# A change to a kernel

A Trainium2 kernel in raw Bass. Each change is traced through the code before it is run; then its result is given, and at the end why.

## The inputs

From the reference program:

~~~python
kernel_name = 'mk_gnn_ffn_d2_gnn_r8_2f459b'
~~~

The reference program's inputs, by name, type and shape:

~~~text
x: float32 [6250, 256]
src: int32 [200000]
dst: int32 [200000]
L0_gnn_W: float32 [256, 256]
L0_gnn_attn_l: float32 [4, 64]
L0_gnn_attn_r: float32 [4, 64]
L0_gnn_bias: float32 [256]
L0_ffn_gate_w: float32 [256, 8]
L0_ffn_gate_b: float32 [8]
L0_ffn_w1: float32 [8, 256, 1024]
L0_ffn_b1: float32 [8, 1024]
L0_ffn_w2: float32 [8, 1024, 256]
L0_ffn_b2: float32 [8, 256]
L1_gnn_W0: float32 [256, 256]
L1_gnn_b0: float32 [256]
L1_gnn_g0: float32 [256]
L1_gnn_bt0: float32 [256]
L1_gnn_W1: float32 [256, 256]
L1_gnn_b1: float32 [256]
L1_gnn_g1: float32 [256]
L1_gnn_bt1: float32 [256]
L1_ffn_Wr: float32 [256, 8]
L1_ffn_br: float32 [8]
L1_ffn_ln_g: float32 [8, 256]
L1_ffn_ln_b: float32 [8, 256]
L1_ffn_W1: float32 [8, 256, 1024]
L1_ffn_b1: float32 [8, 1024]
L1_ffn_W2: float32 [8, 1024, 256]
L1_ffn_b2: float32 [8, 256]
~~~

## The kernel

This version passes the check below. Parts that the changes do not touch are left out, as marked.

~~~python
import math
from contextlib import ExitStack
import numpy as np
import concourse.bass as bass
from concourse import mybir
F32 = mybir.dt.float32
I32 = mybir.dt.int32
BF16 = mybir.dt.bfloat16
F16 = mybir.dt.float16
ALU = mybir.AluOpType
ACT = mybir.ActivationFunctionType
AX_X = mybir.AxisListType.X
RMAX = bass.bass_isa.ReduceOp.max
P = 128
D = 256
KC = D // P
N = 6250
NT = math.ceil(N / P)
LAST = N - (NT - 1) * P
TB = 7
NG = NT // TB
AHEAD = 4
TURN = (0, 1, 2, 0, 1, 2, 1)
HEADS = 4
HD = D // HEADS
E = 200000
# ... lines 27 to 29 left out
UN = 8
# ... lines 31 to 39 left out
AW = 264
GW = D + HEADS
MW = GW + 1
NE = 8
FF = 1024
FC = FF // P
CAP = math.ceil(1.25 * N / NE)
# ... lines 47 to 51 left out
RT0 = math.ceil(CAP / P)
RT1 = NT
# ... lines 54 to 57 left out
ARENA = 30720
VB = 2048
NVB = NBP * EB // VB
VT = math.ceil((N + (E - 1) // VB) / P)
# ... lines 62 to 68 left out
UW = 4
# ... lines 70 to 85 left out
def wait(eng, sem, value):
    if isinstance(value, int) and value <= 0:
        return
    eng.wait_ge(sem, value)
# ... lines 90 to 93 left out
class Chain:
    def __init__(self, eng, sem):
        self.eng, self.sem, self.n = eng, sem, 0
    def __call__(self, ins):
        self.n += 1
        ins.then_inc(self.sem, 1)
        self.eng.wait_ge(self.sem, self.n)
def build(nc, x, src, dst, g0_w, g0_al, g0_ar, g0_bias, f0_gw, f0_gb, f0_w1, f0_b1, f0_w2, f0_b2,
# ... lines 102 to 109 left out
    x_kept = nc.dram_tensor("x_kept", [(NT + 1) * P, D], F32).ap()
# ... lines 111 to 113 left out
    def rows(a, lo, hi):
        return a[lo * P:hi * P, :].rearrange("(t p) d -> p t d", p=P)
    with ExitStack() as ctx:
# ... lines 117 to 120 left out
        def sem(name):
            taken.append(nc.alloc_semaphore(name=name))
            return taken[-1]
# ... lines 124 to 128 left out
        psum = [psum_all[:, i * 512:(i + 1) * 512] for i in range(8)]
        xres = sb("xres", [P, NT, D])
        xflat = xres[:, :, :].rearrange("p t d -> p (t d)")
        arena = sb("arena", [P, ARENA])
# ... lines 133 to 137 left out
        acc = acc_flat.rearrange("p (t d) -> p t d", t=NT)
# ... lines 139 to 147 left out
        bias_bc = room(D)
# ... lines 149 to 155 left out
        W2W = NE * FC * D
        w2_sb = arena[:, 0:W2W].rearrange("p (e c d) -> p e c d", e=NE, c=FC)
# ... lines 158 to 169 left out
        x_back = arena[:, 0:NT * D].rearrange("p (t d) -> p t d", t=NT)
# ... lines 171 to 175 left out
        y_ring = rings[:, 0:TB * D].rearrange("p (t d) -> p t d", t=TB)
        yt_ring = sb("yt_ring", [P, 3, D])
        stage_flat = rings[:, TB * D:]
        stage = stage_flat.rearrange("p (t d) -> p t d", t=TB)
# ... lines 180 to 193 left out
        bn_g = room(D)
        bn_b = room(D)
        centre, total, squares = (rings[:, n * D:(n + 1) * D] for n in range(3))
        own_row = rings[:, 3 * D:5 * D].rearrange("p (u d) -> p u d", u=2)
        square = rings[:, 5 * D:7 * D].rearrange("p (u d) -> p u d", u=2)
        stats = sb("stats", [P, NT, 6])
        lnt = sb("lnt", [P, 6, NT])
        mean, rstd, nmr = lnt[:, 0, :], lnt[:, 1, :], lnt[:, 2, :]
        dis = sb("dis", [P, NT])
        small = sb("small", [P, 64])
        eps = sb("eps", [P, 1])
        tile_one = sb("tile_one", [P, 1])
        valid = sb("valid", [P, NT])
        gate_w = sb("gate_w", [P, KC, NE])
        gate_b = sb("gate_b", [P, NE])
        iota_e = sb("iota_e", [P, NE])
        slot = sb("slot", [P, 4, NT], I32)
# ... lines 211 to 225 left out
            return NKEPT + len(LIVE) * i + LIVE.index(u)
        def cols(a, c):
# ... lines 228 to 234 stand in the diff
                link = Chain(pool, k_c)
                link(pool.memset(idx_ring[:, 0:4], 0))
# ... lines 237 to 259 left out
            def _(sp):
# ... lines 261 to 267 left out
                done = 0
                while done < rowsp:
                    n = min(P, rowsp - done)
                    lo = E + 4 * done
# ... lines 272 to 276 left out
        q_in, q_c, q_pe, q_g, q_t, q_o, q_v, q_z, q_zero = (sem(n) for n in
            ("q_in", "q_c", "q_pe", "q_g", "q_t", "q_o", "q_v", "q_z", "q_zero"))
        HB = NBP // 2
        def count_plan():
            at = [0]
            def tmp(width):
                at[0] += width
                return arena[:, at[0] - width:at[0]]
# ... lines 285 to 287 left out
            both = tmp(VT * P // 2)
# ... lines 289 to 333 left out
            in_, c_, v_, pe_, g_ = (sem("count_" + n) for n in ("in", "c", "v", "pe", "g"))
# ... lines 335 to 342 left out
            def count_dve(dve):
# ... lines 344 to 371 left out
                    mark["ind"] = link.n
                    dve.wait_ge(pe_, 2)
# ... lines 374 to 379 stand in the diff
                    link(dve.tensor_scalar(cidx, ccol, float(NCH - 1), None, ALU.min))
                    mark["cidx"] = link.n
# ... lines 382 to 396 left out
                    for g in range(WG):
                        lo = (g * P + UW - 1) // UW
# ... lines 399 to 569 left out
                    sem(tag + "_" + n) for n in ("oh", "t", "ht", "b", "z", "w", "m", "a", "acc", "c", "one", "low"))
# ... lines 571 to 626 left out
                        def weights(i, u):
                            z = zt[:, u % RB, :, 0:4]
                            act.wait_ge(s_z, UN * i + u + 1)
                            act.activation(z, z, ACT.Relu, scale=-1.0).then_inc(s_low, 1)
                            act.wait_ge(s_low, UN * i + u + 1)
                            act.activation(msg[:, u % RB, :, D:GW], z, ACT.Exp, scale=-1.0).then_inc(s_w, 1)
# ... lines 633 to 749 left out
                    def _(dve):
                        cook_dve(dve)
                        fill_dve(dve)
                        walk_dve(dve)
                    @block.gpsimd
                    def _(pool):
                        fetch_edges(pool)
                    @block.sync
                    def _(sp):
                        keep_sp(sp)
                        walk_sp(sp)
                    @block.tensor
                    def _(pe):
                        cook_pe(pe)
                        fill_pe(pe)
                        walk_pe(pe)
                    @block.scalar
                    def _(act):
                        fill_act(act)
                        walk_act(act)
# ... lines 770 to 794 left out
        zcuts = [(lo, min(TB * D, zspan - lo)) for lo in range(0, zspan, TB * D)]
        zero_to = expert_flat[0:P * zspan].rearrange("(p c) -> p c", p=P)
        count_sp, count_rows, count_dve, count_pe, fetch_pairs, attend_and_count = count_plan()
        with nc.Block() as block:
# ... lines 799 to 884 left out
            def _(pe):
# ... lines 886 to 900 left out
                for k in range(PCH):
                    for a in range(2):
                        for j in range(2):
                            n = (2 * k + a) * 2 + j
                            if n >= 8:
# ... lines 906 to 912 stand in the diff
                if sync:
                    @block.sync
                    def _(sp):
# ... lines 916 to 926 stand in the diff
                    link(dve.tensor_scalar(mean, t_a, 0.5, None, ALU.mult))
                    link(dve.tensor_tensor(t_a, me, mo, ALU.subtract))
                    link(dve.scalar_tensor_tensor(out=t_b, in0=t_a, scalar=0.25, in1=t_a, op0=ALU.mult, op1=ALU.mult))
                    link(dve.tensor_tensor(t_a, ve, vo, ALU.add))
# ... lines 931 to 937 left out
                def _(act):
                    act.wait_ge(s_v, 6)
                    act.activation(t_a, var, ACT.Sqrt, bias=eps[:, 0:1]).then_inc(s_sq, 1)
        def project(tag, width, w_sb, rows_of, evac, load, n_load, before=None, n_before=0, store=None, gather=None):
            s = {n: sem(tag + "_" + n) for n in ("w", "y", "t", "yt", "f", "e", "b", "q", "h", "n")}
            s["out"] = [sem(f"{tag}_out{u}") for u in range(TB)]
            with nc.Block() as block:
                @block.sync
                def _(sp):
                    load(sp, s["w"])
                    if store:
                        rolled(sp, NG, lambda i: [store(sp, s, i, u) for u in range(TB)])
                        for u in range(TB):
                            sp.wait_ge(s["out"][u], 16 * NG)
                if gather:
                    @block.gpsimd
                    def _(pool):
                        gather(pool)
# ... lines 956 to 967 left out
                def _(act):
                    rows = rows_of.get("act")
# ... lines 970 to 972 left out
                    def transposed(i, u):
                        k = i * TB + u
                        act.wait_ge(s["t"], k + 1)
                        wait(act, s["f"], k - 1)
                        act.copy(yt_ring[:, TURN[u], :], psum[TURN[u]][:, 0:D]).then_inc(s["yt"], 1)
# ... lines 978 to 996 left out
                def _(dve):
                    rows = rows_of.get("dve")
                    if before:
                        before(dve, s)
                    def transposed(i, u):
                        k = i * TB + u
                        dve.wait_ge(s["t"], k + 1)
                        wait(dve, s["f"], k - 1)
                        dve.tensor_copy(yt_ring[:, TURN[u], :], psum[TURN[u]][:, 0:D]).then_inc(s["yt"], 1)
# ... lines 1006 to 1054 left out
        def dense_walk(tag, bias, g, bt, wipe):
            a_in, o_pe, o_v, o_r, o_c, o_acc, o_blank, o_wiped, o_k, o_d, o_s, o_sq, o_first, o_mean, o_clear = (
                sem(tag + "_" + n) for n in ("bias", "pe", "v", "r", "c", "acc", "blank", "wiped",
                                             "k", "d", "s", "sq", "first", "mean", "clear"))
# ... lines 1059 to 1070 left out
            with nc.Block() as block:
# ... lines 1072 to 1118 left out
                def _(act):
                    def body(i):
                        for u in range(2):
                            t = 2 * i + u
                            act.wait_ge(o_pe, t + 1)
                            wait(act, o_r, t - 1)
                            act.copy(seen[:, u, :], psum[u][:, 0:D]).then_inc(o_v, 1)
                            if not (isinstance(t, int) and t == 0):
                                act.wait_ge(o_d, t)
                                wait(act, o_s, t - 2)
                                act.activation(square[:, 1 - u, :], xflat[:, bass.ds((t - 1) * D, D)],
                                               ACT.Square).then_inc(o_sq, 1)
                    steps(act, body)
                @block.vector
                def _(dve):
# ... lines 1134 to 1175 left out
                    def two(i):
# ... lines 1177 to 1187 left out
        def own_peaks():
# ... lines 1189 to 1196 left out
            with nc.Block() as block:
                @block.sync
                def _(sp):
                    with sp.If(is_wide(sp)):
                        sp.dma_start(src_sb, src_cols).then_inc(f_in, 16)
                        sp.dma_start(dst_sb, dst_cols).then_inc(f_in, 16)
                @block.gpsimd
                def _(pool):
                    with pool.If(is_wide(pool)):
                        with pool.Fori(0, PAIRS) as n:
                            pool.wait_ge(f_v, ops * n + 2)
                            pool.sem_inc(f_go, 1)
                            for j in range(2):
                                pool.indirect_dma_start(out=got[:, 0, j, 0:AW], out_offset=None, in_=table0,
                                                        in_offset=bass.IndirectOffsetOnAxis(
                                                            ap=idx_ring[:, j:j + 1], axis=0)).then_inc(f_g, 16)
                @block.vector
                def _(dve):
                    def pair(n, own_, t):
                        at = [1]
                        def link(ins):
                            ins.then_inc(f_v, 1)
                            at[0] += 1
                            dve.wait_ge(f_v, ops * n + at[0])
# ... lines 1221 to 1252 left out
                def _(pe):
                    with pe.If(is_wide(pe)):
                        with pe.Fori(0, PAIRS) as n:
                            pe.wait_ge(f_v, ops * n + 4 + 2 * HEADS)
                            for j in range(2):
# ... lines 1258 to 1264 stand in the diff
                sp.dma_start(attn[:, a, :], v.rearrange("h d -> (h d)").partition_broadcast(P)).then_inc(s, 16)
        def build_gat(dve, s):
            dve.wait_ge(s["w"], 48)
            link = Chain(dve, s["b"])
# ... lines 1269 to 1274 left out
        def gat_out_act(act, s, i, u):
# ... lines 1276 to 1279 left out
            act.copy(stage[:, u, 0:GW], psum[3 + TURN[u]][:, 0:GW]).then_inc(s["e"], 1)
        def gat_out_dve(dve, s, i, u):
            k = i * TB + u
            xs = xflat[:, bass.ds(k * D, D)]
            dve.tensor_tensor(xs, xs, y_ring[:, u, :], ALU.add).then_inc(s["h"], 1)
            dve.wait_ge(s["e"], k + 1)
            dve.tensor_copy(el_flat[:, bass.ds(k * HEADS, HEADS)], stage[:, u, D:GW]).then_inc(s["b"], 1)
            dve.tensor_scalar(stage[:, u, GW:AW], stage[:, u, D:GW], 0.2, None, ALU.mult).then_inc(s["q"], 1)
        def gat_store(sp, s, i, u):
            k = i * TB + u
            sp.wait_ge(s["q"], k + 1)
            sp.dma_start(table0[bass.ds(k * P, P), :], stage[:, u, :]).then_inc(s["out"][u], 16)
# ... lines 1292 to 1302 left out
            def _(pool):
                pool.wait_ge(m_v, 3)
                pool.partition_all_reduce(small[:, 8:16], small[:, 0:8], P, RMAX).then_inc(m_p, 1)
                pool.wait_ge(m_p, 1)
            @block.vector
            def _(dve):
                link = Chain(dve, m_v)
                by_head = el_all.rearrange("p t n -> p n t")
                link(dve.tensor_reduce(small[:, 0:4], by_head, AX_X, ALU.max))
                link(dve.tensor_reduce(small[:, 4:8], by_head, AX_X, ALU.min))
                link(dve.tensor_scalar(small[:, 4:8], small[:, 4:8], -1.0, None, ALU.mult))
                dve.wait_ge(m_p, 1)
                link(dve.tensor_tensor(small[:, 16:20], small[:, 8:12], small[:, 12:16], ALU.add))
                link(dve.tensor_reduce(small[:, 20:21], small[:, 16:20], AX_X, ALU.max))
                link(dve.tensor_scalar(wide[:, :], small[0:1, 20:21], SPAN, None, ALU.is_gt))
                link(dve.tensor_copy(peak, small[:, 8:12].unsqueeze(1).broadcast_to([P, NT, HEADS])))
        own_peaks()
        b_v = sem("b_v")
        with nc.Block() as block:
            @block.vector
            def _(dve):
                link = Chain(dve, b_v)
                er, low = er_u[:, :, 0:4], er_u[:, :, 4:8]
                link(dve.tensor_tensor(el_all, er, peak, ALU.add))
                link(dve.scalar_tensor_tensor(out=peak, in0=el_all, scalar=0.2, in1=el_all,
                                              op0=ALU.mult, op1=ALU.max))
                link(dve.scalar_tensor_tensor(out=low, in0=er, scalar=0.2, in1=peak, op0=ALU.mult, op1=ALU.subtract))
                link(dve.tensor_tensor(er, er, peak, ALU.subtract))
                for k in range(3):
                    link(dve.tensor_copy(er_parts[:, :, k, :], er_u[:, :, :]))
                    if k < 2:
                        link(dve.tensor_tensor(er_u[:, :, :], er_u[:, :, :], er_parts[:, :, k, :], ALU.subtract))
# ... lines 1335 to 1391 stand in the diff
                "p (r k t d) -> p r k t d", r=depth, k=choices, t=TB)
            W = TB * NE
            at = [0]
            def tmp(width):
                at[0] += width
                return stage_flat[:, at[0] - width:at[0]]
            def grid():
                return tmp(W).rearrange("p (t e) -> p t e", e=NE)
            probs, hit, place, within, t0 = (grid() for _ in range(5))
            chosen = tmp(W // 2).bitcast(BF16).rearrange("p (t e) -> p t e", e=NE)
            oh = [grid() for _ in range(choices)]
            top = [tmp(TB) for _ in range(choices)]
            red, red2, m = tmp(TB), tmp(TB), tmp(TB)
            iota_m, origin, limit, base, num, tiles_of_e, ends, start, gap = (tmp(NE) for _ in range(9))
# ... lines 1406 to 1411 stand in the diff
                return a.unsqueeze(2).broadcast_to([P, TB, NE])
            def over_t(a):
                return a.unsqueeze(1).broadcast_to([P, TB, NE])
# ... lines 1415 to 1420 left out
            with nc.Block() as block:
                @block.sync
# ... lines 1423 to 1433 stand in the diff
                def _(act):
                    def gate_in(t):
                        g, u = divmod(t, TB)
                        if choices == 1:
                            if u == 0:
# ... lines 1439 to 1444 stand in the diff
                        wait(act, s_out[g % depth], 16 * choices * TB * (g // depth))
                        for k in range(choices):
                            for u in range(TB):
# ... lines 1448 to 1468 stand in the diff
                    def turn(t):
                        g, u = divmod(t, TB)
                        pe.wait_ge(s_y, t + 1)
                        wait(pe, s_yt, t - 2)
                        for c in range(KC):
                            last = pe.transpose(cols(psum[t % 3], c), cols(gate_rows(g, u), c), ident[:, :])
                        last.then_inc(s_t, 1)
                    def product(t):
                        g, u = divmod(t, TB)
                        pe.wait_ge(s_yt, t + 1)
                        wait(pe, s_hit, 2 * (g - 2) + 1)
# ... lines 1480 to 1482 left out
                        last.then_inc(s_f, 1)
                    def counted(g):
                        pe.wait_ge(s_hit, 2 * g + 2)
# ... lines 1486 to 1490 left out
                        for v in range(1, TB):
                            last = pe.matmul(into[:, v + 1:TB + 1, :], all16[:, :],
                                             chosen[:, v:v + 1, :].broadcast_to([P, TB - v, NE]),
                                             start=False, stop=(v == TB - 1))
                        last.then_inc(s_pre, 1)
                    for t in range(NT):
# ... lines 1497 to 1503 stand in the diff
                @block.vector
                def _(dve):
                    link = Chain(dve, s_v)
                    link(dve.tensor_scalar(iota_m, iota_e[:, :], -float(NE), None, ALU.add))
                    link(dve.tensor_scalar(origin, iota_e[:, :], float(region * P), None, ALU.mult))
# ... lines 1509 to 1523 stand in the diff
                        link(dve.tensor_reduce(red, probs, AX_X, ALU.max))
                        dve.tensor_tensor(probs, probs, over_e(red), ALU.subtract).then_inc(s_hit, 1)
                    def choose(g):
                        dve.wait_ge(s_a, g + 1)
# ... lines 1528 to 1541 left out
                        if choices == 1:
                            dve.tensor_copy(chosen, oh[0]).then_inc(s_hit, 1)
                        else:
                            dve.tensor_tensor(chosen, oh[0], oh[1], ALU.add).then_inc(s_hit, 1)
                    def slots(g):
                        dve.wait_ge(s_pre, g + 1)
# ... lines 1548 to 1552 left out
                        wait(dve, s_out[g % depth], 16 * choices * TB * (g // depth))
# ... lines 1554 to 1556 left out
                        for k in range(choices):
# ... lines 1558 to 1570 left out
                            if cap or g == NG - 1:
                                link(dve.tensor_scalar(m, m, -float(1 << 20), float(1 << 20), ALU.mult, ALU.add))
                                link(dve.tensor_tensor(to, red, m, ALU.add))
# ... lines 1574 to 1603 stand in the diff
                    choose(NG - 1)
                    slots(NG - 1)
                    link(dve.tensor_tensor(num, base, origin, ALU.subtract))
# ... lines 1607 to 1623 left out
                def _(pool):
                    for g in range(NG):
                        pool.wait_ge(s_slot, g + 1)
                        if choices == 2:
                            pool.wait_ge(s_row, (g + 1) * choices * TB)
# ... lines 1629 to 1638 left out
        def experts(tag, tiles, w1, b1, b2, func, affine):
            s_w, s_b, s_bt, s_t, s_x, s_h, s_hm, s_y, s_yo, s_go, s_p, s_c, s_k = (
                sem(tag + "_" + n) for n in ("w", "b", "bt", "t", "x", "h", "hm", "y", "yo", "go", "p", "c", "k"))
# ... lines 1642 to 1649 left out
            half = tiles // 2
# ... lines 1651 to 1659 left out
            with nc.Block() as block:
# ... lines 1661 to 1733 left out
                        def link(ins):
                            ins.then_inc(s_c, 1)
                            at[0] += 1
                            dve.wait_ge(s_c, links * k + at[0])
# ... lines 1738 to 1775 left out
                def _(act):
                    act.wait_ge(s_bt, 2)
                    def body(i):
                        for u in range(2):
# ... lines 1780 to 1782 left out
                            for h in range(2):
                                act.wait_ge(s_h, 2 * k + h + 1)
                                for c in range(h * FC // 2, (h + 1) * FC // 2):
                                    last = act.activation(
                                        hmid[:, u, c, :], psum[2 * u + h][:, (c % 4) * P:(c % 4 + 1) * P], func,
                                        bias=b1_sb[:, :, :].rearrange("p e c -> p (e c)")[:, bass.ds(e * FC + c, 1)])
# ... lines 1789 to 1850 left out
        def gcn_middle(act, s, k, u):
            act.wait_ge(s["e"], k + 1)
            act.copy(part(k, 1), stage[:, u, 0:D]).then_inc(s["h"], 1)
# ... lines 1854 to 1862 left out
        def gcn_parts(dve, s, i, u):
            k = i * TB + u
            dve.wait_ge(s["b"], k + 1)
            dve.scalar_tensor_tensor(out=stage[:, u, 0:D], in0=psum[3 + TURN[u]][:, 0:D], scalar=own(dis[:, :], k),
                                     in1=part(k, 0), op0=ALU.mult, op1=ALU.subtract).then_inc(s["e"], 1)
# ... lines 1868 to 1873 left out
        def gcn_last(dve, s, k, u):
            dve.wait_ge(s["h"], k + 1)
            dve.tensor_tensor(part(k, 2), stage[:, u, 0:D], part(k, 1), ALU.subtract).then_inc(s["q"], 1)
        def batchnorm_rows(dve, s, t, u):
            wait(dve, s["t"], t - TB + 1)
# ... lines 1879 to 1895 stand in the diff
                    dve.wait_ge(s_m, 1)
                    link(dve.tensor_scalar(mu, psum[0][:, 0:D], 1.0 / N, None, ALU.mult))
                    link(dve.tensor_tensor(var, mu, mu, ALU.mult))
                    link(dve.scalar_tensor_tensor(out=var, in0=psum[1][:, 0:D], scalar=1.0 / N, in1=var,
                                                  op0=ALU.mult, op1=ALU.subtract))
# ... lines 1901 to 1917 stand in the diff
                    act.activation(var, var, ACT.Sqrt, bias=eps[:, 0:1]).then_inc(s_sq, 1)
                @block.tensor
# ... lines 1920 to 1927 stand in the diff
        def bring_back(sp):
            for g in range(NG):
                sp.dma_start(xres[:, g * TB:(g + 1) * TB, :], rows(x_kept, g * TB, (g + 1) * TB)).then_inc(back[g], 16)
        row_stats("ln2", bring_back, back)
        project("gcn0", D, wgcn, {"act": layernorm_rows}, {"act": gcn_out, "dve": gcn_parts}, load_w(g1_w0), 16)
        dense_walk("gcn0_walk", g1_b0, g1_g0, g1_bt0, True)
        batch_stats("bn0", False)
        project("gcn1", D, wgcn, {"dve": batchnorm_rows}, {"act": gcn_out, "dve": gcn_parts}, load_w(g1_w1), 16)
# ... lines 1936 to 1943 stand in the diff
            @block.sync
            def _(sp):
                flat_to = out.rearrange("r d -> (r d)").rearrange("(a b) -> a b", b=N * D // 640)
                flat_in = x_kept[0:N, :].rearrange("r d -> (r d)").rearrange("(a b) -> a b", b=N * D // 640)
                for g in range(5):
                    sp.dma_start(flat_to[g * P:(g + 1) * P, :], flat_in[g * P:(g + 1) * P, :]).then_inc(written, 16)
                sp.wait_ge(written, 16 * 5)
# ... lines 1951 to 1954 left out
def kernel(**inputs):
# ... lines 1956 to 1959 left out
    for name in _INS:
        a = np.ascontiguousarray(inputs[name])
        arrays[f"in_{name}"] = a
        args.append(nc.dram_tensor(f"in_{name}", a.shape, mybir.dt.from_np(a.dtype), kind="ExternalInput").ap())
    args.append(nc.dram_tensor("out_x", (N, D), F32, kind="ExternalOutput").ap())
    build(nc, *args)
    return run_bass_kernel_spmd(nc, [arrays], core_ids=[0]).results[0]["out_x"]
~~~

## The check

Each version is built for the chip and then run in the instruction-level simulator with its race detector on. The run must end, and the outputs must be finite and agree with the reference within bounds. A version can fail by a data race, a semaphore race, a deadlock, NaN or inf, wrong values, a read of memory that it has not written, or a refusal by the build. The simulator fills memory that was never written with NaN and refuses most reads of bytes that still belong to an earlier tile. The race detector takes semaphore waits and drains, with what follows from them, as order. Queue order serves between TensorE's matmuls and transposes, except in the row-tile case below; on another engine it does not order a compute instruction's write after an earlier compute instruction's read, whatever the distance. It also counts as data races, when nothing orders them, two engines on one PSUM bank and 32-partition quadrant, reads included; two matmuls from different row tiles of one tiling mode into one bank and quadrant; and two Pool instructions in which different Q7 cores both read or both write the same 16 partitions, the cores being counted from each operand's start partition. A wait on an engine's compute instruction covers its earlier compute instructions. Most reads of SBUF or PSUM bytes last written under another tensor's name are refused, padding included.

## Change 1, to the kernel above

~~~diff
--- before.py
+++ after.py
@@ -228,7 +228,7 @@
             return a[:, c * P:(c + 1) * P]
         def own(a, v):
             return a[:, bass.ds(v, 1)]
-        k_c, k_x, k_pad = sem("k_c"), sem("k_x"), sem("k_pad")
+        k_c, k_x, k_pad, k_stats = sem("k_c"), sem("k_x"), sem("k_pad"), sem("k_stats")
         with nc.Block() as block:
             @block.gpsimd
             def _(pool):
@@ -374,6 +374,9 @@
                     link(dve.tensor_scalar(real_of[:, 0, :], psum[4][:, 0:VT], -1.0, p1, ALU.mult, ALU.add))
                     link(dve.tensor_scalar(real_of[:, 1, :], real_of[:, 0, :], float(P), None, ALU.add))
                     mark["real"] = link.n
+                    dve.wait_ge(k_x, 16 * ((NT - 1) // 8 + 1))
+                    for t in range(NT):
+                        dve.bn_stats(stats[:, t:t + 1, :], xres[:, t, :]).then_inc(k_stats, 1)
                     dve.wait_ge(pe_, 3)
                     link(dve.tensor_copy(wcol, psum[5][:, 0:BK]))
                     link(dve.tensor_tensor(ccol, pcol, wcol, ALU.subtract))
@@ -906,7 +909,7 @@
                                 pe.wait_ge(q_t, n - 7)
                             pe.transpose(psum[n % 8][:, 0:P], cooked[:, a, k, j * P:(j + 1) * P],
                                          ident[:, :]).then_inc(q_pe, 1)
-        def row_stats(tag, sync=None, landed=None):
+        def row_stats(tag, sync=None, landed=None, made=None):
             s_st, s_v, s_sq = sem(tag + "_st"), sem(tag + "_v"), sem(tag + "_sq")
             t_a, t_b, var = lnt[:, 3, :], lnt[:, 4, :], lnt[:, 5, :]
             with nc.Block() as block:
@@ -916,11 +919,11 @@
                         sync(sp)
                 @block.vector
                 def _(dve):
-                    for t in range(NT):
+                    for t in [] if made else range(NT):
                         if landed and t % TB == 0:
                             dve.wait_ge(landed[t // TB], 16)
                         dve.bn_stats(stats[:, t:t + 1, :], xres[:, t, :]).then_inc(s_st, 1)
-                    dve.wait_ge(s_st, NT)
+                    dve.wait_ge(made or s_st, NT)
                     link = Chain(dve, s_v)
                     me, ve, mo, vo = (stats[:, :, c] for c in (1, 2, 4, 5))
                     link(dve.tensor_tensor(t_a, me, mo, ALU.add))
@@ -1258,7 +1261,7 @@
                                 for h in range(HEADS):
                                     last = pe.transpose(cols(psum[j], h), masked[:, j, h, :], ident[:, :])
                             last.then_inc(f_t, 1)
-        row_stats("ln0", lambda sp: (sp.wait_ge(q_zero, 16 * len(zcuts)), sp.wait_ge(q_o, 32)))
+        row_stats("ln0", lambda sp: (sp.wait_ge(q_zero, 16 * len(zcuts)), sp.wait_ge(q_o, 32)), None, k_stats)
         def load_gat(sp, s):
             sp.dma_start(wraw, g0_w.rearrange("(c k) n -> k c n", c=KC)).then_inc(s, 16)
             for a, v in enumerate((g0_al, g0_ar)):
@@ -1335,57 +1338,93 @@
         reuse_semaphores()
         attend_and_count()
         reuse_semaphores()
-        a_v, a_s, a_in = sem("a_v"), sem("a_s"), sem("a_in")
-        halves = [stage[:, :, 0:D], y_ring]
-        biased, added = [], []
-        with nc.Block() as block:
-            @block.sync
-            def _(sp):
-                sp.dma_start(bias_bc, g0_bias.partition_broadcast(P)).then_inc(a_in, 16)
-                sp.dma_start(gate_w[:, :, :], f0_gw.rearrange("(c k) n -> k c n", c=KC)).then_inc(a_in, 16)
-                sp.dma_start(gate_b[:, :], f0_gb.partition_broadcast(P)).then_inc(a_in, 16)
-                sp.wait_ge(a_in, 48)
-            @block.vector
-            def _(dve):
-                link = Chain(dve, a_v)
+        class Attended:
+            rows_wide = AW
+            def __init__(self):
+                self.at, self.root, self.set, self.bias, self.exp, self.x = (
+                    sem("ended_" + n) for n in ("at", "root", "set", "bias", "exp", "x"))
+                self.bias_row = arena[:, W2W + 2 * TB * D:W2W + 2 * TB * D + D]
+                self.halves = [arena[:, W2W + r * TB * D:W2W + (r + 1) * TB * D].rearrange("p (t d) -> p t d", t=TB)
+                               for r in range(2)]
+            def sync(self, sp):
+                sp.dma_start(self.bias_row, g0_bias.partition_broadcast(P)).then_inc(self.at, 16)
+            def vector_start(self, dve):
+                link = Chain(dve, self.set)
                 den = acc[:, :, D:GW]
-                def add_exp(g):
-                    xs = xres[:, g * TB:(g + 1) * TB, :]
-                    dve.wait_ge(a_s, 2 * g + 3)
-                    link(dve.scalar_tensor_tensor(out=xs, in0=halves[g % 2], scalar=-1.0, in1=xs,
-                                                  op0=ALU.add, op1=ALU.add))
-                    added.append(link.n)
                 link(dve.tensor_scalar(den, den, 1e-30, None, ALU.max))
                 link(dve.reciprocal(den, den))
                 link(dve.tensor_scalar(lnt[:, 3, :], acc[:, :, GW], 1.0, None, ALU.add))
-                dve.wait_ge(a_s, 1)
+                dve.wait_ge(self.root, 1)
                 link(dve.reciprocal(dis[:, :], lnt[:, 4, :]))
-                dve.wait_ge(a_in, 48)
+                dve.wait_ge(self.at, 16)
+                self.vector_first(dve, 0)
+                self.vector_first(dve, 1)
+            def vector_first(self, dve, g):
+                lo, hi = g * TB, (g + 1) * TB
+                a, xs = acc[:, lo:hi, 0:D], xres[:, lo:hi, :]
+                ah = a.rearrange("p t (h d) -> p t h d", h=HEADS)
+                dve.tensor_tensor(ah, ah, acc[:, lo:hi, D:GW].unsqueeze(3).broadcast_to([P, TB, HEADS, HD]),
+                                  ALU.mult).then_inc(self.bias, 1)
+                dve.wait_ge(self.bias, 2 * g + 1)
+                dve.tensor_tensor(a, a, self.bias_row.unsqueeze(1).broadcast_to([P, TB, D]),
+                                  ALU.add).then_inc(self.bias, 1)
+                dve.wait_ge(self.bias, 2 * g + 2)
+                dve.scalar_tensor_tensor(out=xs, in0=a, scalar=0.0, in1=xs, op0=ALU.max, op1=ALU.add).then_inc(self.x, 1)
+            def vector_last(self, dve, g):
+                xs = xres[:, g * TB:(g + 1) * TB, :]
+                dve.wait_ge(self.exp, 2 * g + 2)
+                dve.wait_ge(self.x, self.before_last(g))
+                dve.scalar_tensor_tensor(out=xs, in0=self.halves[g % 2], scalar=-1.0, in1=xs,
+                                         op0=ALU.add, op1=ALU.add).then_inc(self.x, 1)
+            def before_last(self, g):
+                return g + min(g + 2, NG)
+            def done(self, g):
+                return self.before_last(g) + 1
+            def scalar_start(self, act):
+                act.wait_ge(self.set, 3)
+                act.activation(lnt[:, 4, :], lnt[:, 3, :], ACT.Sqrt).then_inc(self.root, 1)
+                self.scalar(act, 0)
+                self.scalar(act, 1)
+            def scalar(self, act, g):
+                act.wait_ge(self.bias, 2 * g + 2)
+                if g >= 2:
+                    act.wait_ge(self.x, self.done(g - 2))
+                half = self.halves[g % 2]
+                act.activation(half, acc[:, g * TB:(g + 1) * TB, 0:D], ACT.Relu, scale=-1.0).then_inc(self.exp, 1)
+                act.wait_ge(self.exp, 2 * g + 1)
+                act.activation(half, half, ACT.Exp, scale=-1.0).then_inc(self.exp, 1)
+        class Normed:
+            rows_wide = D
+            def __init__(self):
+                self.mul, self.x = sem("normed_mul"), sem("normed_x")
+                self.back = [sem(f"normed_back{g}") for g in range(NG)]
+            def sync(self, sp):
                 for g in range(NG):
-                    t0, t1 = g * TB, (g + 1) * TB
-                    a, xs = acc[:, t0:t1, 0:D], xres[:, t0:t1, :]
-                    ah = a.rearrange("p t (h d) -> p t h d", h=HEADS)
-                    link(dve.tensor_tensor(ah, ah, acc[:, t0:t1, D:GW].unsqueeze(3).broadcast_to([P, TB, HEADS, HD]),
-                                           ALU.mult))
-                    link(dve.tensor_tensor(a, a, bias_bc.unsqueeze(1).broadcast_to([P, TB, D]), ALU.add))
-                    biased.append(link.n)
-                    link(dve.scalar_tensor_tensor(out=xs, in0=a, scalar=0.0, in1=xs, op0=ALU.max, op1=ALU.add))
-                    if g:
-                        add_exp(g - 1)
-                add_exp(NG - 1)
-            @block.scalar
-            def _(act):
-                act.wait_ge(a_v, 3)
-                act.activation(lnt[:, 4, :], lnt[:, 3, :], ACT.Sqrt).then_inc(a_s, 1)
-                for g in range(NG):
-                    act.wait_ge(a_v, max(biased[g], added[g - 2] if g >= 2 else 0))
-                    act.activation(halves[g % 2], acc[:, g * TB:(g + 1) * TB, 0:D], ACT.Relu, scale=-1.0).then_inc(a_s, 1)
-                    act.wait_ge(a_s, 2 * g + 2)
-                    act.activation(halves[g % 2], halves[g % 2], ACT.Exp, scale=-1.0).then_inc(a_s, 1)
-        def serve(tag, choices, cap, region, gate, gate_bias, w2):
-            s_w, s_w2, s_keep, s_y, s_t, s_yt, s_f, s_v, s_a, s_hit, s_pre, s_row, s_slot, s_two = (
+                    sp.dma_start(x_back[:, g * TB:(g + 1) * TB, :],
+                                 rows(x_kept, g * TB, (g + 1) * TB)).then_inc(self.back[g], 16)
+            def vector_start(self, dve):
+                self.vector_first(dve, 0)
+                self.vector_first(dve, 1)
+            def vector_first(self, dve, g):
+                a = xres[:, g * TB:(g + 1) * TB, :]
+                dve.tensor_tensor(a, a, scaled_g.unsqueeze(1).broadcast_to([P, TB, D]), ALU.mult).then_inc(self.mul, 1)
+                dve.wait_ge(self.mul, 2 * g + 1)
+                dve.tensor_tensor(a, a, scaled_b.unsqueeze(1).broadcast_to([P, TB, D]), ALU.add).then_inc(self.mul, 1)
+            def vector_last(self, dve, g):
+                a = xres[:, g * TB:(g + 1) * TB, :]
+                dve.wait_ge(self.back[g], 16)
+                dve.wait_ge(self.mul, 2 * g + 2)
+                dve.tensor_tensor(a, a, x_back[:, g * TB:(g + 1) * TB, :], ALU.add).then_inc(self.x, 1)
+            def done(self, g):
+                return g + 1
+            def scalar_start(self, act):
+                return
+            def scalar(self, act, g):
+                return
+        def serve(tag, choices, cap, region, gate, gate_bias, w2, make):
+            s_w, s_w2, s_keep, s_y, s_t, s_yt, s_f, s_v, s_a, s_hit, s_pre, s_row, s_slot, s_bn, s_var, s_root, s_ln = (
                 sem(tag + "_" + n) for n in ("w", "w2", "keep", "y", "t", "yt", "f", "v", "a", "hit", "pre", "row",
-                                             "slot", "two"))
+                                             "slot", "bn", "var", "root", "ln"))
             depth = 4 // choices
             s_out = [sem(f"{tag}_out{r}") for r in range(depth)]
             send = arena[:, send_at:send_at + 4 * TB * RW].rearrange(
@@ -1406,6 +1445,7 @@
             num_i = tmp(NE).bitcast(I32)
             reach = tmp((NE - 1) * P)[0:1, :].rearrange("p (e n) -> p e n", e=NE - 1)
             te = tmp(P)[0:1, :]
+            both, apart, square, root = (tmp(TB) for _ in range(4))
             assert at[0] <= TB * AW
             scale2, shift2 = lnt[:, 3, :], lnt[:, 4, :]
             def over_e(a):
@@ -1423,11 +1463,20 @@
                 def _(sp):
                     sp.dma_start(gate_w[:, :, :], gate.rearrange("(c k) n -> k c n", c=KC)).then_inc(s_w, 16)
                     sp.dma_start(gate_b[:, :], gate_bias.partition_broadcast(P)).then_inc(s_w, 16)
+                    make.sync(sp)
+                    def weights(e):
+                        sp.dma_start(w2_sb[:, e, :, :], w2[e].rearrange("(c k) d -> k c d", c=FC)).then_inc(s_w2, 16)
+                    def free_after(e):
+                        read = min((e + 1) * FC * D, NT * make.rows_wide)
+                        return math.ceil(read / (TB * make.rows_wide)) - 1
+                    weights(NE - 1)
                     for g in range(NG):
+                        sp.wait_ge(make.x, make.done(g))
                         sp.dma_start(rows(x_kept, g * TB, (g + 1) * TB),
                                      xres[:, g * TB:(g + 1) * TB, :]).then_inc(s_keep, 16)
-                    for e in range(NE):
-                        sp.dma_start(w2_sb[:, e, :, :], w2[e].rearrange("(c k) d -> k c d", c=FC)).then_inc(s_w2, 16)
+                        for e in range(NE - 1):
+                            if free_after(e) == g:
+                                weights(e)
                     sp.wait_ge(s_keep, 16 * NG)
                     sp.wait_ge(s_w2, 16 * NE)
                 @block.scalar
@@ -1439,6 +1488,8 @@
                                 wait(act, s_out[g % depth], 16 * TB * (g // depth))
                         else:
                             wait(act, s_t, t - TB + 1)
+                        if u == 0:
+                            act.wait_ge(s_ln, choices * g + 1)
                         act.activation(gate_rows(g, u), xres[:, t, :], ACT.Identity, bias=nmr[:, t:t + 1],
                                        scale=rstd[:, t:t + 1]).then_inc(s_y, 1)
                     def send_in(g):
@@ -1448,21 +1499,38 @@
                                 t = g * TB + u
                                 act.activation(send[:, g % depth, k, u, 0:D], xres[:, t, :], ACT.Identity,
                                                bias=shift2[:, t:t + 1], scale=scale2[:, t:t + 1]).then_inc(s_row, 1)
-                    for t in range(TB):
-                        gate_in(t)
-                    if choices == 2:
-                        act.wait_ge(s_two, 2)
-                        act.activation(scale2, scale2, ACT.Sqrt, bias=eps[:, 0:1]).then_inc(s_two, 1)
+                    def turned(t):
+                        act.wait_ge(s_t, t + 1)
+                        wait(act, s_f, t - 2)
+                        act.copy(yt_ring[:, t % 3, :], psum[t % 3][:, 0:D]).then_inc(s_yt, 1)
+                    def deviation(g):
+                        lo, hi = g * TB, (g + 1) * TB
+                        act.wait_ge(s_var, choices * g + 1)
+                        act.activation(root, lnt[:, 5, lo:hi], ACT.Sqrt, bias=eps[:, 0:1]).then_inc(s_root, 1)
+                        if choices == 2:
+                            act.wait_ge(s_var, 2 * g + 2)
+                            act.activation(root, scale2[:, lo:hi], ACT.Sqrt, bias=eps[:, 0:1]).then_inc(s_root, 1)
+                    make.scalar_start(act)
+                    deviation(0)
                     for g in range(NG):
+                        lo = g * TB
+                        for u in range(TB):
+                            gate_in(lo + u)
+                            if lo + u:
+                                turned(lo + u - 1)
+                            if u == 2 and g:
+                                act.wait_ge(s_hit, 2 * g - 1)
+                                act.activation(probs, probs, ACT.Exp).then_inc(s_a, 1)
                         if g + 1 < NG:
-                            for u in range(TB):
-                                gate_in((g + 1) * TB + u)
-                        act.wait_ge(s_hit, 2 * g + 1)
-                        act.activation(probs, probs, ACT.Exp).then_inc(s_a, 1)
+                            deviation(g + 1)
+                        if g + 2 < NG:
+                            make.scalar(act, g + 2)
                         if choices == 2:
-                            if g == 0:
-                                act.wait_ge(s_two, 6)
+                            act.wait_ge(s_ln, 2 * g + 2)
                             send_in(g)
+                    turned(NT - 1)
+                    act.wait_ge(s_hit, 2 * NG - 1)
+                    act.activation(probs, probs, ACT.Exp).then_inc(s_a, 1)
                 @block.tensor
                 def _(pe):
                     pe.wait_ge(s_w, 32)
@@ -1497,7 +1565,7 @@
                         turn(t)
                         if t:
                             product(t - 1)
-                        if t % TB == 3 and t > TB:
+                        if t % TB == 5 and t > TB:
                             counted(t // TB - 1)
                     product(NT - 1)
                     counted(NG - 1)
@@ -1509,15 +1577,38 @@
                     link(dve.tensor_copy(base, origin))
                     if cap:
                         link(dve.tensor_scalar(limit, origin, float(cap), None, ALU.add))
-                    if choices == 2:
-                        var = lnt[:, 5, :]
-                        dve.tensor_tensor(scale2, var, rstd, ALU.mult).then_inc(s_two, 1)
-                        dve.wait_ge(s_two, 1)
-                        dve.tensor_tensor(scale2, scale2, rstd, ALU.mult).then_inc(s_two, 1)
-                    def transposed(t):
-                        dve.wait_ge(s_t, t + 1)
-                        wait(dve, s_f, t - 2)
-                        dve.tensor_copy(yt_ring[:, t % 3, :], psum[t % 3][:, 0:D]).then_inc(s_yt, 1)
+                    def row_sums(g):
+                        lo, hi = g * TB, (g + 1) * TB
+                        me, ve, mo, vo = (stats[:, lo:hi, c] for c in (1, 2, 4, 5))
+                        dve.wait_ge(make.x, make.done(g))
+                        for t in range(lo, hi):
+                            dve.bn_stats(stats[:, t:t + 1, :], xres[:, t, :]).then_inc(s_bn, 1)
+                        dve.wait_ge(s_bn, hi)
+                        link(dve.tensor_tensor(both, me, mo, ALU.add))
+                        link(dve.tensor_tensor(apart, me, mo, ALU.subtract))
+                        link(dve.scalar_tensor_tensor(out=square, in0=apart, scalar=0.25, in1=apart,
+                                                      op0=ALU.mult, op1=ALU.mult))
+                        link(dve.tensor_tensor(apart, ve, vo, ALU.add))
+                        dve.scalar_tensor_tensor(out=lnt[:, 5, lo:hi], in0=apart, scalar=1.0 / D, in1=square,
+                                                 op0=ALU.mult, op1=ALU.add).then_inc(s_var, 1)
+                    def row_scales(g):
+                        lo, hi = g * TB, (g + 1) * TB
+                        r1, r2 = rstd[:, lo:hi], scale2[:, lo:hi]
+                        dve.wait_ge(s_root, choices * g + 1)
+                        link(dve.reciprocal(r1, root))
+                        dve.scalar_tensor_tensor(out=nmr[:, lo:hi], in0=both, scalar=-0.5, in1=r1,
+                                                 op0=ALU.mult, op1=ALU.mult).then_inc(s_ln, 1)
+                        if choices == 2:
+                            link(dve.tensor_tensor(r2, lnt[:, 5, lo:hi], r1, ALU.mult))
+                            dve.tensor_tensor(r2, r2, r1, ALU.mult).then_inc(s_var, 1)
+                    def second_scales(g):
+                        lo, hi = g * TB, (g + 1) * TB
+                        r1, r2 = rstd[:, lo:hi], scale2[:, lo:hi]
+                        dve.wait_ge(s_root, 2 * g + 2)
+                        link(dve.reciprocal(r2, root))
+                        link(dve.tensor_tensor(r2, r2, r1, ALU.mult))
+                        dve.scalar_tensor_tensor(out=shift2[:, lo:hi], in0=both, scalar=-0.5, in1=r2,
+                                                 op0=ALU.mult, op1=ALU.mult).then_inc(s_ln, 1)
                     def scores(g):
                         dve.wait_ge(s_f, (g + 1) * TB)
                         link(dve.tensor_tensor(probs, logits(g), over_t(gate_b[:, :]), ALU.add))
@@ -1574,30 +1665,26 @@
                             else:
                                 link(dve.tensor_copy(to, red))
                         dve.sem_inc(s_slot, 1)
+                    make.vector_start(dve)
+                    make.vector_last(dve, 0)
+                    row_sums(0)
+                    row_scales(0)
+                    if choices == 2:
+                        second_scales(0)
                     for g in range(NG):
-                        lo = g * TB
-                        if g == 0 and choices == 2:
-                            for t in range(3):
-                                transposed(t)
-                            dve.wait_ge(s_two, 3)
-                            dve.reciprocal(scale2, scale2).then_inc(s_two, 1)
-                            dve.wait_ge(s_two, 4)
-                            dve.tensor_tensor(scale2, scale2, rstd, ALU.mult).then_inc(s_two, 1)
-                            dve.wait_ge(s_two, 5)
-                            dve.scalar_tensor_tensor(out=shift2, in0=mean, scalar=-1.0, in1=scale2,
-                                                     op0=ALU.mult, op1=ALU.mult).then_inc(s_two, 1)
-                            for t in range(3, TB):
-                                transposed(t)
-                            continue
                         if g:
-                            transposed(lo)
                             scores(g - 1)
-                        for u in range(1 if g else 0, 4):
-                            transposed(lo + u)
+                        if g + 1 < NG:
+                            make.vector_last(dve, g + 1)
+                            row_sums(g + 1)
                         if g:
                             choose(g - 1)
-                        for u in range(4, TB):
-                            transposed(lo + u)
+                        if g + 1 < NG:
+                            row_scales(g + 1)
+                        if g + 2 < NG:
+                            make.vector_first(dve, g + 2)
+                        if g + 1 < NG and choices == 2:
+                            second_scales(g + 1)
                         if g:
                             slots(g - 1)
                     scores(NG - 1)
@@ -1879,17 +1966,12 @@
             dve.tensor_tensor(y_ring[:, u, :], xflat[:, bass.ds(t * D, D)], bn_g, ALU.mult).then_inc(s["n"], 1)
             dve.wait_ge(s["n"], t + 1)
             dve.tensor_tensor(y_ring[:, u, :], y_ring[:, u, :], bn_b, ALU.add).then_inc(s["y"], 1)
-        def batch_stats(tag, add_to_x):
+        scaled_g, scaled_b = (arena[:, W2W + n * D:W2W + (n + 1) * D] for n in range(2))
+        def batch_stats(tag, apart):
             s_m, s_v, s_sq = (sem(tag + "_" + n) for n in ("m", "v", "sq"))
-            s_back = [sem(f"{tag}_back{g_}") for g_ in range(NG)]
+            to_g, to_b = (scaled_g, scaled_b) if apart else (bn_g, bn_b)
             mu, var = stage[:, 0, 0:D], stage[:, 1, 0:D]
             with nc.Block() as block:
-                if add_to_x:
-                    @block.sync
-                    def _(sp):
-                        for g_ in range(NG):
-                            sp.dma_start(x_back[:, g_ * TB:(g_ + 1) * TB, :],
-                                         rows(x_kept, g_ * TB, (g_ + 1) * TB)).then_inc(s_back[g_], 16)
                 @block.vector
                 def _(dve):
                     link = Chain(dve, s_v)
@@ -1901,17 +1983,9 @@
                     link(dve.tensor_scalar(var, var, 0.0, None, ALU.max))
                     dve.wait_ge(s_sq, 1)
                     link(dve.reciprocal(var, var))
-                    link(dve.tensor_tensor(bn_g, bn_g, var, ALU.mult))
-                    link(dve.tensor_tensor(mu, mu, bn_g, ALU.mult))
-                    link(dve.tensor_tensor(bn_b, bn_b, mu, ALU.subtract))
-                    if add_to_x:
-                        for g_ in range(NG):
-                            a = xres[:, g_ * TB:(g_ + 1) * TB, :]
-                            xs = x_back[:, g_ * TB:(g_ + 1) * TB, :]
-                            link(dve.tensor_tensor(a, a, bn_g.unsqueeze(1).broadcast_to([P, TB, D]), ALU.mult))
-                            link(dve.tensor_tensor(a, a, bn_b.unsqueeze(1).broadcast_to([P, TB, D]), ALU.add))
-                            dve.wait_ge(s_back[g_], 16)
-                            link(dve.tensor_tensor(a, a, xs, ALU.add))
+                    link(dve.tensor_tensor(to_g, bn_g, var, ALU.mult))
+                    link(dve.tensor_tensor(mu, mu, to_g, ALU.mult))
+                    link(dve.tensor_tensor(to_b, bn_b, mu, ALU.subtract))
                 @block.scalar
                 def _(act):
                     act.wait_ge(s_v, 4)
@@ -1920,8 +1994,7 @@
                 def _(pe):
                     pe.matmul(psum[0][:, 0:D], ones[:, :], total, start=True, stop=True)
                     pe.matmul(psum[1][:, 0:D], ones[:, :], squares, start=True, stop=True).then_inc(s_m, 1)
-        row_stats("ln1")
-        serve("serve0", 1, CAP, RT0, f0_gw, f0_gb, f0_w2)
+        serve("serve0", 1, CAP, RT0, f0_gw, f0_gb, f0_w2, Attended())
         experts("ffn0", TILES0, f0_w1, f0_b1, f0_b2, ACT.Relu, None)
         reuse_semaphores()
         back = [sem(f"back{g}") for g in range(NG)]
@@ -1936,8 +2009,7 @@
         dense_walk("gcn1_walk", g1_b1, g1_g1, g1_bt1, False)
         batch_stats("bn1", True)
         reuse_semaphores()
-        row_stats("ln3")
-        serve("serve1", 2, None, RT1, f1_wr, f1_br, f1_w2)
+        serve("serve1", 2, None, RT1, f1_wr, f1_br, f1_w2, Normed())
         experts("ffn1", TILES1, f1_w1, f1_b1, f1_b2, ACT.Gelu, (f1_lg, f1_lb))
         written = sem("written")
         with nc.Block() as block:
~~~

### Trace

1. The diff, hunk by hunk.
- Adds semaphore `k_stats`.
- `count_dve`: 49 `bn_stats` from `xres` into `stats`, after `k_x` reaches 112.
- `row_stats` takes `made`, skips its own `bn_stats` and waits on `made`; `ln0` passes `k_stats`.
- The attention epilogue block becomes class `Attended` (semaphores at, root, set, bias, exp, x; `halves` and `bias_row` in `arena` above `W2W`). The batchnorm tail becomes `Normed` (`mul`, `x`, `back`).
- `serve` gains `make` and the semaphores `s_bn`, `s_var`, `s_root`, `s_ln`; `s_two` goes. It also gains four small `tmp(TB)` tiles.
- SP: `w2_sb` loads are interleaved with the `x_kept` stores behind `make.x`.
- ACT takes over the `yt_ring` copies, and the per-group Sqrt and the epilogue halves, ACT's already, move into `serve`.
- PE: `counted` moves from `t % TB == 3` to 5.
- DVE: `row_sums`, `row_scales`, `second_scales`, and a new loop order.
- `batch_stats` writes `scaled_g`/`scaled_b` for bn1. The `ln1` and `ln3` calls to `row_stats` go.

2. Early `bn_stats`. NT = ceil(6250/128) = 49, so the wait is 16 * ((48)//8 + 1) = 112, matching seven DMAs of eight tiles. The loads of `xres` and the fill of its last tile's spare rows are in left-out lines, so the padding cannot be decided here. `k_stats` rises one per tile to 49, and `dve.wait_ge(made or s_st, NT)` waits for 49. Each `bn_stats` writes its own six columns. The count agrees.

3. Space above `W2W`. W2W = 8*8*256 = 16384. `halves` take 2*1792 words, to 19968; `bias_row` ends at 20224, inside ARENA 30720. Does `send` overlap them? `send_at` is in left-out lines, so this stays unsettled by the print.

4. Weights over `acc`. With `rows_wide` = 264, a group is 1848 words. `free_after(0)` = ceil(2048/1848)-1 = 1; e=1 gives 2, e=2 gives 3, e=3 gives 4, e=4 gives 5, and e=5 and e=6 give 6. Expert 7 starts at 14336, past 49*264 = 12936, if `acc` starts at the arena's base. SP issues `weights(e)` only after `sp.wait_ge(make.x, make.done(g))`. If `done(g)` names `vector_last(g)`, that instruction has already waited `exp >= 2g+2`, which covers ACT's read of group g; the DVE's own reads precede it under the same semaphore. The shape of this protection is sound, provided `done` counts properly. That depends on the order of increments of `x`.

5. Trace of `self.x` in `Attended` on DVE. The only printed increments are one at the end of `vector_first` and one at the end of `vector_last`.
- `vector_start`: three links on `set`. ACT's Sqrt raises `root` after `set >= 3`, then comes the reciprocal, then `at >= 16` from the bias DMA. Next come `vector_first(0)` and `vector_first(1)`. Their inner waits are `bias >= 1`, 2, 3, 4, each met by the preceding instruction. `x` ends at 2.
- `make.vector_last(dve, 0)`: waits `exp >= 2`. ACT `scalar(0)` needs `bias >= 2`, present, and raises `exp` to 2. Then `x >= before_last(0)` = 0 + min(2, 7) = 2, met. `x` becomes 3 = `done(0)`.

6. Before the loop. `row_sums(0)` waits `x >= 3`, met, then `s_bn >= 7`, met. It raises `s_var` to 1. ACT `deviation(0)` waits for 1 and raises `s_root` to 1. `row_scales(0)` waits for 1, met, and raises `s_ln`. Nothing here increments `x`, so it stays 3.

7. Loop trip g=0. `scores` is skipped. `if g + 1 < NG: make.vector_last(dve, g + 1)` runs `vector_last(dve, 1)`.
- `dve.wait_ge(self.exp, 4)`: ACT's `scalar_start` already issued `scalar(1)`, which needs `bias >= 4`. That is present, so the wait is met.
- `dve.wait_ge(self.x, self.before_last(1))`: `before_last(1)` = 1 + min(3, 7) = 4.
Can `x` be 4 here? It has counted first(0), first(1) and last(0), hence 3. The fourth increment would come from `vector_first(2)`, which stands later in the same trip: `if g + 2 < NG: make.vector_first(dve, g + 2)`, after `choose` and `row_scales(g + 1)`. The formula assumes groups 0 to g+1 have had their first part before `vector_last(g)`. The loop gives only 0 to g for g >= 1. DVE waits on its own later instruction.

8. Could another engine supply the increment? SP and ACT only wait on `make.x`. `Attended.scalar` raises `exp` alone. PE and Pool do not name `make` in the printed lines. A DVE wait holds that queue, so `vector_first(2)` is never reached. The wait needs 4 and `x` stays at 3 on every schedule.

9. Do the others stall with it? SP stores group 0 after `x >= 3`, then waits for `done(1)` = 5 and stops. ACT runs group 0's `gate_in` and all but the last of its `turned`, then `deviation(1)` waits `s_var >= 2`, which needs `row_sums(1)` behind the stuck wait. PE stops for want of `s_y` 8. Pool waits for `s_slot` 1, issued by `slots(0)`. All five streams end up behind DVE.

10. A middle and a last trip of the same count. For g=3 the formula gives 3+5 = 8, while the issue order provides firsts 0..3 and lasts 0..2, which is 7. For g=6 it gives 6+7 = 13, and the order supplies 7+6 = 13. The mismatch therefore covers g = 1..5 only, and trip g=0 already meets it.

11. Other places. `Normed` uses `x` only in `vector_last` with `done(g)` = g+1 and no `before_last`, which matches. Its `mul` counts are 2g+1 and 2g+2 in call order, also matching. `s_var` for choices 2 runs 2g+1, then 2g+2, in DVE order. Moving `counted` to 5 leaves `s_hit >= 2g+2` reachable: ACT does the Exp after u == 2, and `choose` needs no later turn. `row_sums(g+1)` rewrites `both` only after its readers for group g were issued on the same engine and covered by later waits. In `deviation(g+1)`, `root` is rewritten after `s_var`, which follows DVE's linked reciprocal.

12. Weighing. The unseen placement of `send` and the padding fill are only open questions. The wait for 4 on a semaphore that holds 3, with its only remaining source behind it on the same queue, is certain in `serve0`. The forecast is a hang in the first `serve` block, at `vector_last(1)`.

Verdict before the run: it deadlocks (chance of passing: 3 in 100).

### Result

The version deadlocked.

~~~text
DeadlockException: Deadlock detected!
simulate(): machine quiescent with 18 timeline(s) still parked — deadlock:
  core 0 I-36073: parked on SemWait { wait: SyncWait { sync_type: semaphore, id: 105, ant_name: Some("ended_x"), wait_mode: sem_ge_imm, wait_value: Some(5), wait_reg: None }, receive_overhead_ns: 0 }
  core 0 I-36131: parked on SemWait { wait: SyncWait { sync_type: semaphore, id: 120, ant_name: Some("serve0_var"), wait_mode: sem_ge_imm, wait_value: Some(2), wait_reg: None }, receive_overhead_ns: 8 }
  core 0 I-36408: parked on SemWait { wait: SyncWait { sync_type: semaphore, id: 109, ant_name: Some("serve0_y"), wait_mode: sem_ge_imm, wait_value: Some(8), wait_reg: None }, receive_overhead_ns: 12 }
  core 0 I-36866: parked on SemWait { wait: SyncWait { sync_type: semaphore, id: 105, ant_name: Some("ended_x"), wait_mode: sem_ge_imm, wait_value: Some(4), wait_reg: None }, receive_overhead_ns: 7 }
[cut]
~~~

## Trying a fix

Step 7 found this fault: the `ended_x` wait for 4 is `before_last(1)`, and step 9 accounts for the waits on 5, on `serve0_var` 2 and on `serve0_y` 8. `before_last` must count the increments actually issued, `g + max(g + 1, 2)`; `done` then follows.

~~~diff
--- before.py
+++ after.py
@@ -1378,5 +1378,5 @@
                                          op0=ALU.add, op1=ALU.add).then_inc(self.x, 1)
             def before_last(self, g):
-                return g + min(g + 2, NG)
+                return g + max(g + 1, 2)
             def done(self, g):
                 return self.before_last(g) + 1
~~~

The waits become 2, 3, 5, 7, 9, 11 and 13, each equal to the increments already issued, and `done(6)` is 14, the total. Every increment of `x` is on a DVE compute instruction, so SP's and ACT's lower counts stay ordered. The remaining risk is a fault the hang hid: a race reported later, the unseen `send_at`, or the second `serve`. The printed counts of both `serve` calls agree, so a pass is likelier than not. Chance of passing: 77 in 100.

The patched version passed the check.

The run confirms that the recounted waits end the hang, and that no fault hidden behind it shows in either `serve` call; the patched version was not run on a chip. The patch cures the fault and keeps every part of the change. Each wait for the last part still covers all the increments issued before it, so it adds no order beyond what the change meant. The printed code shows no second place to mend.

## Why change 1 failed

A wait must not exceed the increments issued before it when only its own queue can supply more. The rule follows from the code. Before the change `Chain` waited for the number that it had just counted, and ACT's waits on `a_v`, but for a literal 3 that the first three links met, used `biased` and `added`, recorded from `link.n` at issue, so no wait on `a_v` asked for more than the increments already counted. The Trainium skill's page on debugging hangs names unsatisfiable semaphore waits as a cause, so a chip would likely hang too.

The trace in hindsight. Step 7 decided it, and step 8 showed that no other engine raises the semaphore. Step 9's waits of 5, 2 and 8 all appear in the message; its Pool wait is not among the printed lines. Step 10 recounts correctly. Step 2's "seven DMAs of eight tiles" rested on left-out lines: the printed wait is 112, and 49 tiles would not fill seven eights. Steps 2 and 3 left the padding fill and `send_at` open; the pass of the patched version, which keeps those lines, settles both for the checker only.

To carry over. When one engine's work is split into first and last parts issued in a new order, list its increments in issue order and compare each same-queue wait value for the first trips, a middle one and the last with the count already issued.
